# A change to a kernel

A Trainium2 kernel in raw Bass. Each change is traced through the code before it is run; then its result is given, and at the end why.

## The inputs

The reference program's inputs, by name, type and shape:

~~~text
x: float32 [100000, 128]
src: int32 [25000]
dst: int32 [25000]
edge_attr_50: float32 [25000, 50]
edge_weight: float32 [25000]
L0_gnn_W_n2m: float32 [128, 64]
L0_gnn_W_edge: float32 [50, 64]
L0_gnn_W_q: float32 [64, 64]
L0_gnn_b_q: float32 [64]
L0_gnn_W_k: float32 [64, 64]
L0_gnn_b_k: float32 [64]
L0_gnn_W_v: float32 [64, 64]
L0_gnn_b_v: float32 [64]
L0_gnn_W_e: float32 [64, 64]
L0_gnn_W_skip: float32 [64, 64]
L0_gnn_b_skip: float32 [64]
L0_gnn_W_beta: float32 [192, 1]
L0_gnn_W_m2n: float32 [64, 128]
L1_gnn_w1: float32 [128, 128]
L1_gnn_w2: float32 [128, 128]
L1_gnn_b: float32 [128]
~~~

## The kernel

This version passes the check below. Parts that the changes do not touch are left out, as marked.

~~~python
from contextlib import ExitStack
import concourse.bass as bass
from concourse import mybir
F32 = mybir.dt.float32
BF16 = mybir.dt.bfloat16
I32 = mybir.dt.int32
ALU = mybir.AluOpType
ACT = mybir.ActivationFunctionType
AX_X = mybir.AxisListType.X
P = 128
D = 128
DM = 64
R = 50
H = 4
C = DM // H
NJ = 4
GN = NJ * P
U = 4
EPS = 1e-5
TOP = 88.0
FAR = 1e38
NZ = 3
NP = 1
QSCALE = 1.0 / C ** 0.5
def wait(eng, sem, value):
    if not (isinstance(value, int) and value <= 0):
        eng.wait_ge(sem, value)
def live(k, lag, n):
    return not isinstance(k, int) or 0 <= k - lag < n
def back(k, u, it, lag):
    return k - lag, (u - lag) % U, it + (u - lag) // U
def uses(n, slot):
    return -(-(n - slot) // U)
def run_steps(eng, n, lag, step):
    first, whole = max(1, -(-lag // U)), (n - 1) // U
    for k in range(first * U):
        step(k, k % U, k // U)
    with eng.Fori(first, whole) as it:
        for u in range(U):
            step(it * U + u, u, it)
    for k in range(whole * U, n + lag):
        step(k, k % U, k // U)
def gnn_kernel(nc, x, xT, src, dst, ea, ew, w_n2mT, w_edgeT, w_q, b_q, w_k, b_k, w_v, b_v,
               w_e, w_skip, b_skip, w_beta, w_m2n, w_1, w_2, b_1, out):
    N = x.shape[0]
    E = src.shape[1]
    T = -(-E // (P * U)) * U
    EP = P * T
    G = -(-N // (GN * U)) * U
    assert G == T and G * GN - N < GN and EP - E < T
    VLAST = T - (EP - E)
    T2 = T // 2
    T4 = T // NJ
    h_tab = nc.dram_tensor("h_tab", (N, D), F32, kind="Internal").ap()
    hd_scr = nc.dram_tensor("hd_scr", (T2, P, 2 * D), F32, kind="Internal").ap()
    dst_tab = nc.dram_tensor("dst_s", (EP + 2, 1), I32, kind="Internal").ap()
    ea_s = nc.dram_tensor("ea_s", (EP, R), F32, kind="Internal").ap()
    ea_t = ea_s.rearrange("(p t) r -> p t r", p=P)
    src_tab = nc.dram_tensor("src_s", (E, 1), I32, kind="Internal").ap()
    ew_tab = nc.dram_tensor("ew_s", (E, 1), F32, kind="Internal").ap()
    dst_s, src_s, ew_s = (tab.rearrange("n a -> a n") for tab in (dst_tab, src_tab, ew_tab))
    with ExitStack() as ctx:
        def sb(name, shape, dt=F32):
            return ctx.enter_context(nc.sbuf_tensor(name, shape, dt))
        def sem(name):
            return ctx.enter_context(nc.semaphore(name))
        pt = ctx.enter_context(nc.psum_tensor("pt", [P, 2, 512], F32))
        pk = ctx.enter_context(nc.psum_tensor("pk", [P, 2, 512], F32))
        pd = ctx.enter_context(nc.psum_tensor("pd", [P, 2, NJ, 256], F32))
        pd_bank = pd[:, :, :, :].rearrange("p s (b j) n -> p s b (j n)", b=2)
        big = sb("big", [P, D * T])
        xdT_all = big[:, :].rearrange("p (t n) -> p t n", t=T)
        agg = xdT_all
        val = sb("val", [P, H, C, T])
        alpha = sb("alpha", [P, H, T])
        scan_buf = sb("scan_buf", [P, H * (4 * T + 1)])
        def scan_part(first, n):
            return scan_buf[:, H * first:H * (first + n)].rearrange("p (h t) -> p h t", h=H)
# ... lines 79 to 82 left out
        same = sb("same", [P, T])
# ... lines 84 to 91 left out
        ring_b = sb("ring_b", [P, U, D])
        pair = sb("pair", [P, 2, 2 * D])
# ... lines 94 to 100 left out
        o3 = sb("o3", [P, 2, 2 * DM])
        xg = sb("xg", [P, U, GN])
        xd2T = xg[:, :, 0:2 * D]
        hd2 = xg[:, :, 2 * D:4 * D]
        xgT = scan_buf[:, 0:U * GN].rearrange("p (u n) -> p u n", u=U)
        hpre = sb("hpre", [P, U, GN])
        hout_own = sb("hout", [P, 2, GN])
        hout = [hout_own[:, 0, :], hout_own[:, 1, :],
                scan_buf[:, U * GN:(U + 1) * GN], scan_buf[:, (U + 1) * GN:(U + 2) * GN]]
        idx2 = sb("idx2", [P, U, 2], I32)
        em = sb("em", [P, 2, NJ])
        ep = sb("ep", [P, 2, NJ])
        beta = sb("beta", [P, 2, NJ])
        stats = sb("stats", [P, U, NJ // 2, 2, 3])
        lv = sb("lv", [P, U, NJ // 2, 2])
        rs = sb("rs", [P, U, NJ // 2, 2])
        nb = sb("nb", [P, U, NJ // 2, 2])
        def rs_of(ju, i):
            return rs[:, ju, i // 2, i % 2:i % 2 + 1]
        def nb_of(ju, i):
            return nb[:, ju, i // 2, i % 2:i % 2 + 1]
        def mean_of(ju, i):
            return stats[:, ju, i // 2, i % 2, 1:2]
        ident = sb("ident", [P, P])
# ... lines 125 to 127 left out
        w_sx = sb("w_sx", [P, 2 * D + 1])
        r_o = sb("r_o", [P, 2, 2 * D + 1])
        r_c = sb("r_c", [DM, D + 1])
        ones3 = sb("ones3", [P, P], BF16)
        bias3 = sb("bias3", [P, 3 * D + 1], BF16)
        w1_sb = sb("w1_sb", [P, D])
        w2_sb = sb("w2_sb", [P, D])
        bias_x2 = bias3[:, 0:D + 1].rearrange("p (a n) -> p a n", a=1).to_broadcast([P, 2, D + 1])
        bias_z4 = bias3[:, 2 * D + 1:3 * D + 1].rearrange("p (a n) -> p a n", a=1).to_broadcast([P, NJ, D])
# ... lines 137 to 157 left out
        CH = EP // 8
# ... lines 159 to 174 left out
        S = {n: sem(n) for n in (
# ... lines 176 to 183 left out
            "agg_b2", "run_b2", "t_d2", "hT_d2", "mm_d2", "u_d2", "bn_d2", "lv_d2", "rs_d2", "out_d2", "na_d2",
            "ag_c", "t_c", "tc_c", "mm_c", "u_c", "bn_c", "lv_c", "rs_c", "z_c")}
        ring = {n: [sem(f"{n}{u}") for u in range(U)] for n in (
            "xs_in", "xd_in", "ea_in", "xg_in", "xgT_in", "h_st",
            "xl_in", "hd_st", "h_sc", "hs_in", "hg_in", "z_st", "hd_in", "z_sc")}
        last = T // U * 16
        n0 = N - GN
        def node0(g):
            return n0 if isinstance(g, int) and g == G - 1 else g * GN
        def rows_of(tab, g):
            b = node0(g)
            if isinstance(b, int):
                return tab[b:b + GN, :].rearrange("(p j) f -> p (j f)", j=NJ)
            return tab[bass.ds(b, GN), :].rearrange("(p j) f -> p (j f)", j=NJ)
        def store_group(eng, tab, st, j, ju):
            if isinstance(j, int) and j == G - 1:
                for q in range(U):
                    eng.wait_ge(ring[st][q], last - (16 if q == ju else 0))
            eng.dma_start(rows_of(tab, j), hout[ju]).then_inc(ring[st][ju], 16)
        block = ctx.enter_context(nc.Block())
        @block.sync
        def _(sp):
# ... lines 206 to 256 left out
            sp.wait_ge(S["mv_a"], T)
            sp.wait_ge(S["pre_d1"], G)
            def step_b1(k, u, it):
                if live(k, 0, T2):
                    wait(sp, S["mm_b1"], k - U + 1)
                    sp.dma_start(xd2T[:, u, :], (xdT_all[:, 2 * k:2 * k + 2, :] if isinstance(k, int)
                                 else xdT_all[:, bass.ds(k * 2, 2), :]).rearrange("p a n -> p (a n)"))\
                        .then_inc(ring["xl_in"][u], 16)
                if live(k, 5, T2):
                    j, ju, _ = back(k, u, it, 5)
                    wait(sp, S["h_b1"], j + 1)
                    wait(sp, S["na_b1"], j + 1)
                    sp.dma_start(hd_scr[j, :, :] if isinstance(j, int)
                                 else hd_scr[bass.ds(j, 1), :, :].rearrange("a p n -> (a p) n"),
                                 hd2[:, ju, :]).then_inc(ring["hd_st"][ju], 16)
            run_steps(sp, T2, 5, step_b1)
            def step_b2(k, u, it):
                if live(k, 0, G):
                    wait(sp, S["u_d2"], k - U + 1)
                    sp.dma_start(xg[:, u, :], rows_of(h_tab, k)).then_inc(ring["hg_in"][u], 16)
            for q in range(U):
                sp.wait_ge(ring["h_sc"][q], 32 * uses(T2, q))
                sp.wait_ge(ring["hd_st"][q], 16 * uses(T2, q))
            sp.wait_ge(S["mm_b1"], T2)
            run_steps(sp, G, 0, step_b2)
# ... lines 282 to 294 left out
        def _(gp):
# ... lines 296 to 352 left out
                    gp.tensor_copy(xdT_all[:, j, :], ring_c[:, j % 2, :]).then_inc(S["mv_a"], 1)
# ... lines 354 to 367 left out
            for q in range(U):
                gp.wait_ge(ring["h_st"][q], last)
            for k in range(T2):
                u = k % U
                gp.wait_ge(S["h_b1"], k + 1)
                gp.wait_ge(S["na_b1"], k + 1)
                for i in range(2):
                    gp.indirect_dma_start(out=h_tab[:, :],
                                          out_offset=bass.IndirectOffsetOnAxis(ap=sidx[:, 2 * k + i:2 * k + i + 1], axis=0),
                                          in_=hd2[:, u, i * D:(i + 1) * D], in_offset=None, bounds_check=top_row,
                                          oob_is_err=False).then_inc(ring["h_sc"][u], 16)
            for q in range(U):
                gp.wait_ge(ring["h_sc"][q], 32 * uses(T2, q))
# ... lines 381 to 407 left out
        def _(pe):
# ... lines 409 to 455 left out
            pe.transpose(pt[:, 1, 0:DM + H], cumT[0:DM + H, 0:P], ident[0:DM + H, 0:DM + H]).then_inc(S["sc_pe"], 1)
            pe.wait_ge(S["sc"], 6)
            def step_b1(k, u, it):
                if live(k, 0, T2):
                    wait(pe, S["os_b1"], k + 1)
                    wait(pe, S["oT_b1"], k - 1)
                    pe.transpose(pt[:, u % 2, 0:P], o3[:, u % 2, :], ident[:, :]).then_inc(S["t_b1"], 1)
                if live(k, 1, T2):
                    j, ju, itj = back(k, u, it, 1)
                    wait(pe, ring["xl_in"][ju], 16 * (itj + 1))
                    wait(pe, S["oT_b1"], j + 1)
                    wait(pe, S["pre_b1"], j - 1)
                    for i in range(2):
                        o = pd_bank[:, ju % 2, i, 0:2 * D + 1]
                        pe.matmul(o, ones3[:, :], bias3[:, 0:2 * D + 1], start=True, stop=False)
                        pe.matmul(o, xd2T[:, ju, i * D:(i + 1) * D], w_sx[:, :], start=False, stop=False)
                        mm = pe.matmul(o, ring_b[:, ju % 2, :], r_o[:, i, :], start=False, stop=True)
                    mm.then_inc(S["mm_b1"], 1)
            run_steps(pe, T2, 1, step_b1)
            pe.wait_ge(S["pre_b1"], T2)
            def step_b2(k, u, it):
                if live(k, 0, G):
                    wait(pe, ring["hg_in"][u], 16 * (it + 1))
                    wait(pe, S["hT_d2"], k - 1)
                    for j in range(NJ):
                        mm = pe.transpose(pt[:, u % 2, j * P:(j + 1) * P], xg[:, u, j * D:(j + 1) * D], ident[:, :])
                    mm.then_inc(S["t_d2"], 1)
                if live(k, 1, G):
                    g, gu, _ = back(k, u, it, 1)
                    wait(pe, S["hT_d2"], g + 1)
                    wait(pe, S["u_d2"], g - 1)
                    pe.matmul(pk[:, gu % 2, :].rearrange("p (j f) -> p j f", j=NJ), ones3[:, :], bias_z4,
                              start=True, stop=False)
                    for j in range(NJ):
                        mm = pe.matmul(pk[:, gu % 2, j * D:(j + 1) * D], xgT[:, gu % 2, j * P:(j + 1) * P],
                                       w1_sb[:, :], start=False, stop=j == NJ - 1)
                    mm.then_inc(S["mm_d2"], 1)
            run_steps(pe, G, 1, step_b2)
# ... lines 494 to 524 left out
        def inv_std(act, spread, per, log_v, r, mv_sem, lv_sem, rs_sem, j):
            wait(act, mv_sem, j + 1)
            act.activation(log_v, spread, ACT.Ln, bias=eps_c[:, 0:1], scale=per).then_inc(lv_sem, 1)
            wait(act, lv_sem, j + 1)
            act.activation(r, log_v, ACT.Exp, scale=-0.5).then_inc(rs_sem, 1)
        def exp_minus(act, e, logit, cl_sem, em_sem, j):
            act.activation(e, logit, ACT.Relu, bias=top_c[:, 0:1]).then_inc(cl_sem, 1)
            wait(act, cl_sem, j + 1)
            act.activation(e, e, ACT.Exp, bias=top_c[:, 0:1], scale=-1.0).then_inc(em_sem, 1)
# ... lines 534 to 536 left out
        def _(act):
# ... lines 538 to 550 left out
            def scale_rows(ju, n, first=0):
                for i in range(first, n):
                    ins = act.activation(hout[ju][:, i * D:(i + 1) * D], hpre[:, ju, i * D:(i + 1) * D],
                                         ACT.Identity, bias=nb_of(ju, i), scale=rs_of(ju, i))
                return ins
# ... lines 556 to 593 left out
            def step_b1(k, u, it):
                if live(k, 0, T2):
                    wait(act, S["t_b1"], k + 1)
                    wait(act, S["mm_b1"], k - 1)
                    act.activation(ring_b[:, u % 2, :], pt[:, u % 2, 0:P], ACT.Copy).then_inc(S["oT_b1"], 1)
                if live(k, 1, T2):
                    j, ju, _ = back(k, u, it, 1)
                    wait(act, S["mm_b1"], j + 1)
                    wait(act, S["pre_b1"], j - 1)
                    exp_minus(act, em[:, ju % 2, 0:2], pd_bank[:, ju % 2, :, D], S["cl_b1"], S["em_b1"], j)
                    act.activation(pair[:, ju % 2, :].rearrange("p (i f) -> p i f", i=2),
                                   pd_bank[:, ju % 2, :, D + 1:2 * D + 1], ACT.Copy).then_inc(S["xb_b1"], 1)
                if live(k, 4, T2):
                    j, ju, itj = back(k, u, it, 4)
                    wait(act, S["h_b1"], j + 1)
                    wait(act, ring["h_sc"][ju], 32 * itj)
                    wait(act, ring["hd_st"][ju], 16 * itj)
                    for i in range(NP):
                        ins = act.activation(hd2[:, ju, i * D:(i + 1) * D], hpre[:, ju, i * D:(i + 1) * D],
                                             ACT.Identity, bias=nb_of(ju, i), scale=rs_of(ju, i))
                    ins.then_inc(S["na_b1"], 1)
                if live(k, 2, T2):
                    j, ju, _ = back(k, u, it, 2)
                    inv_std(act, stats[:, ju, 0, :, 2], 1.0 / D, lv[:, ju, 0, :], rs[:, ju, 0, :],
                            S["bn_b1"], S["lv_b1"], S["rs_b1"], j)
            run_steps(act, T2, 4, step_b1)
            act.wait_ge(S["sc"], 6)
            def step_b2(k, u, it):
                if live(k, 0, G):
                    wait(act, S["t_d2"], k + 1)
                    wait(act, S["mm_d2"], k - 1)
                    act.activation(xgT[:, u % 2, :], pt[:, u % 2, :], ACT.Copy).then_inc(S["hT_d2"], 1)
                if live(k, 4, G):
                    j, ju, itj = back(k, u, it, 4)
                    wait(act, S["out_d2"], j + 1)
                    wait(act, ring["z_st"][ju], 16 * itj)
                    scale_rows(ju, NZ).then_inc(S["na_d2"], 1)
                if live(k, 5, G):
                    j, ju, _ = back(k, u, it, 5)
                    wait(act, S["na_d2"], j + 1)
                    store_group(act, out, "z_st", j, ju)
                if live(k, 2, G):
                    j, ju, _ = back(k, u, it, 2)
                    inv_std(act, stats[:, ju, :, :, 2], 1.0 / D, lv[:, ju, :, :], rs[:, ju, :, :],
                            S["bn_d2"], S["lv_d2"], S["rs_d2"], j)
            run_steps(act, T, 5, step_b2)
# ... lines 640 to 652 left out
        def _(dve):
            chain = [0]
            s_ch = sem("chain")
            def link(ins):
                chain[0] += 1
                ins.then_inc(s_ch, 1)
                dve.wait_ge(s_ch, chain[0])
# ... lines 660 to 677 left out
            dve.tensor_tensor(r_o[0:DM, 0, D:D + 1], beta_w[:, 0:1], beta_w[:, 2:3], ALU.add).then_inc(S["r_o"], 1)
# ... lines 679 to 740 left out
            def pair_stats(ju, pairs):
                for i in range(pairs):
                    two = hpre[:, ju, 2 * i * D:2 * (i + 1) * D].rearrange("p (j f) -> p f j", j=2)
                    ins = dve.bn_stats(stats[:, ju, i, :, :].rearrange("p j s -> p (j s)"), two)
                return ins
            def neg_mean(ju, pairs):
                return dve.scalar_tensor_tensor(out=nb[:, ju, 0:pairs, :], in0=stats[:, ju, 0:pairs, :, 1],
                                                scalar=-1.0, in1=rs[:, ju, 0:pairs, :], op0=ALU.mult, op1=ALU.mult)
            def normalise(to, pieces, ju, n, first=0):
                for i in range(first, n):
                    ins = dve.tensor_scalar(to(i), pieces(i), mean_of(ju, i), rs_of(ju, i),
                                            ALU.subtract, ALU.mult)
                return ins
# ... lines 754 to 797 left out
            dve.tensor_copy(sum_b[:, 0:H], pfar[:, T - 1:T].to_broadcast([P, H])).then_inc(S["sc"], 1)
# ... lines 799 to 836 left out
            dve.tensor_copy(sum_b[:, DM:DM + H], cdec[:, :, T - 1]).then_inc(S["sc"], 1)
# ... lines 838 to 861 left out
            def step_b1(k, u, it):
                if live(k, 0, T2):
                    wait(dve, S["t_b1"], k - 1)
                    dve.tensor_copy(o3[:, u % 2, :].rearrange("p (i h c) -> p h c i", i=2, h=H),
                                    val[:, :, :, 2 * k:2 * k + 2] if isinstance(k, int)
                                    else val[:, :, :, bass.ds(k * 2, 2)]).then_inc(S["os_b1"], 1)
                if live(k, 2, T2):
                    j, ju, _ = back(k, u, it, 2)
                    wait(dve, S["em_b1"], j + 1)
                    dve.tensor_scalar(ep[:, ju % 2, 0:2], em[:, ju % 2, 0:2], 1.0, None, ALU.add)\
                        .then_inc(S["ep_b1"], 1)
                    wait(dve, S["ep_b1"], j + 1)
                    dve.reciprocal(beta[:, ju % 2, 0:2], ep[:, ju % 2, 0:2]).then_inc(S["be_b1"], 1)
                    wait(dve, S["xb_b1"], j + 1)
                    wait(dve, S["h_b1"], j - U + 2)
                    wait(dve, S["na_b1"], j - U + 2)
                    wait(dve, S["be_b1"], j + 1)
                    for i in range(2):
                        ins = dve.scalar_tensor_tensor(out=hpre[:, ju, i * D:(i + 1) * D],
                                                       in0=pd_bank[:, ju % 2, i, 0:D], scalar=beta[:, ju % 2, i:i + 1],
                                                       in1=pair[:, ju % 2, i * D:(i + 1) * D],
                                                       op0=ALU.mult, op1=ALU.add)
                    ins.then_inc(S["pre_b1"], 1)
                    wait(dve, S["pre_b1"], j + 1)
                    pair_stats(ju, 1).then_inc(S["bn_b1"], 1)
                if live(k, 3, T2):
                    j, ju, itj = back(k, u, it, 3)
                    wait(dve, S["rs_b1"], j + 1)
                    neg_mean(ju, 1)
                    wait(dve, ring["h_sc"][ju], 32 * itj)
                    wait(dve, ring["hd_st"][ju], 16 * itj)
                    normalise(lambda i: hd2[:, ju, i * D:(i + 1) * D],
                              lambda i: hpre[:, ju, i * D:(i + 1) * D], ju, 2, NP).then_inc(S["h_b1"], 1)
            run_steps(dve, T2, 3, step_b1)
            dve.wait_ge(S["na_b1"], T2)
            dve.tensor_tensor_scan(psame[:, :], same[:, :], ones_t[:, :], 1.0, ALU.mult, ALU.mult)
            def step_b2(k, u, it):
                if live(k, 4, T) and (not isinstance(k, int) or k > 4):
                    j = k - 4
                    wait(dve, S["agg_b2"], j + 1)
                    wait(dve, S["run_b2"], j - 1)
                    if isinstance(j, int):
                        now, before, sk = agg[:, j, :], agg[:, j - 1, :], same[:, j:j + 1]
                    else:
                        now = agg[:, bass.ds(j, 1), :].rearrange("p a n -> p (a n)")
                        before = agg[:, bass.ds(j - 1, 1), :].rearrange("p a n -> p (a n)")
                        sk = same[:, bass.ds(j, 1)]
                    dve.scalar_tensor_tensor(out=now, in0=before, scalar=sk, in1=now, op0=ALU.mult, op1=ALU.add)\
                        .then_inc(S["run_b2"], 1)
                if live(k, 1, G):
                    j, ju, itj = back(k, u, it, 1)
                    wait(dve, S["out_d2"], j - U + 1)
                    wait(dve, S["na_d2"], j - U + 1)
                    wait(dve, S["mm_d2"], j + 1)
                    wait(dve, ring["hg_in"][ju], 16 * (itj + 1))
                    dve.scalar_tensor_tensor(out=hpre[:, ju, :], in0=pk[:, ju % 2, :], scalar=0.0,
                                             in1=xg[:, ju, :], op0=ALU.max, op1=ALU.add).then_inc(S["u_d2"], 1)
                if live(k, 3, G):
                    g, gu, itg = back(k, u, it, 3)
                    wait(dve, S["rs_d2"], g + 1)
                    neg_mean(gu, NJ // 2)
                    wait(dve, ring["z_st"][gu], 16 * itg)
                    normalise(lambda i: hout[gu][:, i * D:(i + 1) * D],
                              lambda i: hpre[:, gu, i * D:(i + 1) * D], gu, NJ, NZ).then_inc(S["out_d2"], 1)
                if live(k, 1, G):
                    wait(dve, S["u_d2"], j + 1)
                    pair_stats(ju, NJ // 2).then_inc(S["bn_d2"], 1)
            run_steps(dve, G, 5, step_b2)
# ... lines 930 to 932 left out
            dve.tensor_copy(sum_b, psame[:, T - 1:T].to_broadcast([P, D])).then_inc(S["sc"], 1)
# ... lines 934 to 966 left out
_OUT = ((100000, 128), "float32")
def kernel(**inputs):
# ... lines 969 to 975 left out
    whole = n // GN
# ... lines 977 to 989 left out
    args = {k: nc.dram_tensor(f"in_{k}", v.shape, _mybir.dt.from_np(v.dtype), kind="ExternalInput").ap()
            for k, v in arrays.items()}
    out = nc.dram_tensor("out_z", _OUT[0], _mybir.dt.from_np(_np.dtype(_OUT[1])), kind="ExternalOutput").ap()
# ... lines 993 to 996 left out
~~~

## The check

Each version is built for the chip and then run in the instruction-level simulator with its race detector on. The run must end, and the outputs must be finite and agree with the reference within bounds. A version can fail by a data race, a semaphore race, a deadlock, NaN or inf, wrong values, a read of memory that it has not written, or a refusal by the build. The simulator fills memory that was never written with NaN and refuses most reads of bytes that still belong to an earlier tile.

## Change 1, to the kernel above

~~~diff
--- before.py
+++ after.py
@@ -51,7 +51,9 @@
     VLAST = T - (EP - E)
     T2 = T // 2
     T4 = T // NJ
+    G1 = T2 // 2
     h_tab = nc.dram_tensor("h_tab", (N, D), F32, kind="Internal").ap()
+    h_two = nc.dram_tensor("h_two", (G1 * GN, D), F32, kind="Internal").ap()
     hd_scr = nc.dram_tensor("hd_scr", (T2, P, 2 * D), F32, kind="Internal").ap()
     dst_tab = nc.dram_tensor("dst_s", (EP + 2, 1), I32, kind="Internal").ap()
     ea_s = nc.dram_tensor("ea_s", (EP, R), F32, kind="Internal").ap()
@@ -100,10 +102,15 @@
         prod = sb("prod", [P, 2, DM])
         o3 = sb("o3", [P, 2, 2 * DM])
         xg = sb("xg", [P, U, GN])
-        xd2T = xg[:, :, 0:2 * D]
-        hd2 = xg[:, :, 2 * D:4 * D]
+        alpha_row = alpha[:, :, :].rearrange("p h t -> p (h t)")
+        hd2 = [alpha_row[:, 2 * D * i:2 * D * (i + 1)] for i in range(3)]             + [ring_b[:, 2:4, :].rearrange("p a f -> p (a f)")]
+        stats_b = sb("stats_b", [P, U, 2, 3])
+        lv_b = sb("lv_b", [P, U, 2])
+        rs_b = sb("rs_b", [P, U, 2])
+        nb_b = sb("nb_b", [P, U, 2])
         xgT = scan_buf[:, 0:U * GN].rearrange("p (u n) -> p u n", u=U)
         hpre = sb("hpre", [P, U, GN])
+        hpre_b = scan_buf[:, 2 * GN:4 * GN].rearrange("p (u n) -> p u n", u=U)
         hout_own = sb("hout", [P, 2, GN])
         hout = [hout_own[:, 0, :], hout_own[:, 1, :],
                 scan_buf[:, U * GN:(U + 1) * GN], scan_buf[:, (U + 1) * GN:(U + 2) * GN]]
@@ -181,11 +188,11 @@
             "sc", "sc_pe", "sc_act", "sc_pool",
             "os_b1", "t_b1", "oT_b1", "mm_b1", "cl_b1", "em_b1", "xb_b1", "ep_b1", "be_b1", "pre_b1", "bn_b1",
             "lv_b1", "rs_b1", "h_b1", "na_b1",
-            "agg_b2", "run_b2", "t_d2", "hT_d2", "mm_d2", "u_d2", "bn_d2", "lv_d2", "rs_d2", "out_d2", "na_d2",
+            "h_cp", "agg_b2", "run_b2", "t_d2", "hT_d2", "mm_d2", "u_d2", "bn_d2", "lv_d2", "rs_d2", "out_d2", "na_d2",
             "ag_c", "t_c", "tc_c", "mm_c", "u_c", "bn_c", "lv_c", "rs_c", "z_c")}
         ring = {n: [sem(f"{n}{u}") for u in range(U)] for n in (
             "xs_in", "xd_in", "ea_in", "xg_in", "xgT_in", "h_st",
-            "xl_in", "hd_st", "h_sc", "hs_in", "hg_in", "z_st", "hd_in", "z_sc")}
+            "hd_st", "h_sc", "hs_in", "hg_in", "z_st", "hd_in", "z_sc")}
         last = T // U * 16
         n0 = N - GN
         def node0(g):
@@ -200,6 +207,8 @@
                 for q in range(U):
                     eng.wait_ge(ring[st][q], last - (16 if q == ju else 0))
             eng.dma_start(rows_of(tab, j), hout[ju]).then_inc(ring[st][ju], 16)
+        def bank_of(g):
+            return (g - G1 + 1) % 2 if g >= G1 else 0
         block = ctx.enter_context(nc.Block())
         @block.sync
         def _(sp):
@@ -254,31 +263,34 @@
                     wait(sp, S["na_d1"], j + 1)
                     store_group(sp, h_tab, "h_st", j, ju)
             run_steps(sp, T, 5, step_a)
-            sp.wait_ge(S["mv_a"], T)
+            for q in range(U):
+                sp.wait_ge(ring["h_st"][q], last)
+            def load_h(g):
+                if g >= U:
+                    sp.wait_ge(S["u_d2"], g - U + 1)
+                if g == G1:
+                    for q in range(U):
+                        sp.wait_ge(ring["h_sc"][q], 32 * uses(T2, q))
+                sp.dma_start(xg[:, g % U, :], rows_of(h_two if g < G1 else h_tab, g)).then_inc(ring["hg_in"][g % U], 16)
+            for g in range(G1):
+                sp.dma_start(rows_of(h_two, g), rows_of(h_tab, g)).then_inc(S["h_cp"], 16)
+            sp.wait_ge(S["h_cp"], 16 * G1)
+            sp.wait_ge(S["mm_d1"], G)
             sp.wait_ge(S["pre_d1"], G)
-            def step_b1(k, u, it):
-                if live(k, 0, T2):
-                    wait(sp, S["mm_b1"], k - U + 1)
-                    sp.dma_start(xd2T[:, u, :], (xdT_all[:, 2 * k:2 * k + 2, :] if isinstance(k, int)
-                                 else xdT_all[:, bass.ds(k * 2, 2), :]).rearrange("p a n -> p (a n)"))\
-                        .then_inc(ring["xl_in"][u], 16)
-                if live(k, 5, T2):
-                    j, ju, _ = back(k, u, it, 5)
-                    wait(sp, S["h_b1"], j + 1)
-                    wait(sp, S["na_b1"], j + 1)
-                    sp.dma_start(hd_scr[j, :, :] if isinstance(j, int)
-                                 else hd_scr[bass.ds(j, 1), :, :].rearrange("a p n -> (a p) n"),
-                                 hd2[:, ju, :]).then_inc(ring["hd_st"][ju], 16)
-            run_steps(sp, T2, 5, step_b1)
-            def step_b2(k, u, it):
-                if live(k, 0, G):
-                    wait(sp, S["u_d2"], k - U + 1)
-                    sp.dma_start(xg[:, u, :], rows_of(h_tab, k)).then_inc(ring["hg_in"][u], 16)
+            for g in range(U):
+                load_h(g)
+            for s in range(T2 + 5):
+                j, g = s - 5, s // 2 + 2
+                if j >= 0:
+                    sp.wait_ge(S["h_b1"], j + 1)
+                    sp.wait_ge(S["na_b1"], j + 1)
+                    sp.dma_start(hd_scr[j, :, :], hd2[j % U]).then_inc(ring["hd_st"][j % U], 16)
+                if s % 2 == 1 and U <= g < G1:
+                    load_h(g)
+            for g in range(G1, G):
+                load_h(g)
             for q in range(U):
-                sp.wait_ge(ring["h_sc"][q], 32 * uses(T2, q))
                 sp.wait_ge(ring["hd_st"][q], 16 * uses(T2, q))
-            sp.wait_ge(S["mm_b1"], T2)
-            run_steps(sp, G, 0, step_b2)
             for q in range(T4):
                 u = q % U
                 if q < U:
@@ -367,6 +379,7 @@
                              ALU.mult).then_inc(S["sc_pool"], 1)
             for q in range(U):
                 gp.wait_ge(ring["h_st"][q], last)
+            gp.wait_ge(S["h_cp"], 16 * G1)
             for k in range(T2):
                 u = k % U
                 gp.wait_ge(S["h_b1"], k + 1)
@@ -374,7 +387,7 @@
                 for i in range(2):
                     gp.indirect_dma_start(out=h_tab[:, :],
                                           out_offset=bass.IndirectOffsetOnAxis(ap=sidx[:, 2 * k + i:2 * k + i + 1], axis=0),
-                                          in_=hd2[:, u, i * D:(i + 1) * D], in_offset=None, bounds_check=top_row,
+                                          in_=hd2[u][:, i * D:(i + 1) * D], in_offset=None, bounds_check=top_row,
                                           oob_is_err=False).then_inc(ring["h_sc"][u], 16)
             for q in range(U):
                 gp.wait_ge(ring["h_sc"][q], 32 * uses(T2, q))
@@ -455,42 +468,55 @@
             pe.wait_ge(S["sc"], 5)
             pe.transpose(pt[:, 1, 0:DM + H], cumT[0:DM + H, 0:P], ident[0:DM + H, 0:DM + H]).then_inc(S["sc_pe"], 1)
             pe.wait_ge(S["sc"], 6)
-            def step_b1(k, u, it):
-                if live(k, 0, T2):
-                    wait(pe, S["os_b1"], k + 1)
-                    wait(pe, S["oT_b1"], k - 1)
-                    pe.transpose(pt[:, u % 2, 0:P], o3[:, u % 2, :], ident[:, :]).then_inc(S["t_b1"], 1)
-                if live(k, 1, T2):
-                    j, ju, itj = back(k, u, it, 1)
-                    wait(pe, ring["xl_in"][ju], 16 * (itj + 1))
-                    wait(pe, S["oT_b1"], j + 1)
-                    wait(pe, S["pre_b1"], j - 1)
-                    for i in range(2):
-                        o = pd_bank[:, ju % 2, i, 0:2 * D + 1]
-                        pe.matmul(o, ones3[:, :], bias3[:, 0:2 * D + 1], start=True, stop=False)
-                        pe.matmul(o, xd2T[:, ju, i * D:(i + 1) * D], w_sx[:, :], start=False, stop=False)
-                        mm = pe.matmul(o, ring_b[:, ju % 2, :], r_o[:, i, :], start=False, stop=True)
-                    mm.then_inc(S["mm_b1"], 1)
-            run_steps(pe, T2, 1, step_b1)
-            pe.wait_ge(S["pre_b1"], T2)
-            def step_b2(k, u, it):
-                if live(k, 0, G):
-                    wait(pe, ring["hg_in"][u], 16 * (it + 1))
-                    wait(pe, S["hT_d2"], k - 1)
-                    for j in range(NJ):
-                        mm = pe.transpose(pt[:, u % 2, j * P:(j + 1) * P], xg[:, u, j * D:(j + 1) * D], ident[:, :])
-                    mm.then_inc(S["t_d2"], 1)
-                if live(k, 1, G):
-                    g, gu, _ = back(k, u, it, 1)
-                    wait(pe, S["hT_d2"], g + 1)
-                    wait(pe, S["u_d2"], g - 1)
-                    pe.matmul(pk[:, gu % 2, :].rearrange("p (j f) -> p j f", j=NJ), ones3[:, :], bias_z4,
-                              start=True, stop=False)
-                    for j in range(NJ):
-                        mm = pe.matmul(pk[:, gu % 2, j * D:(j + 1) * D], xgT[:, gu % 2, j * P:(j + 1) * P],
-                                       w1_sb[:, :], start=False, stop=j == NJ - 1)
-                    mm.then_inc(S["mm_d2"], 1)
-            run_steps(pe, G, 1, step_b2)
+            def b1_turn(k):
+                pe.wait_ge(S["os_b1"], k + 1)
+                if k > 0:
+                    pe.wait_ge(S["oT_b1"], k)
+                pe.transpose(pt[:, 1, 0:P], o3[:, k % 2, :], ident[:, :]).then_inc(S["t_b1"], 1)
+            def b1_product(j):
+                pe.wait_ge(S["oT_b1"], j + 1)
+                if j > 1:
+                    pe.wait_ge(S["pre_b1"], j - 1)
+                for i in range(2):
+                    o = pd_bank[:, j % 2, i, 0:2 * D + 1]
+                    pe.matmul(o, ones3[:, :], bias3[:, 0:2 * D + 1], start=True, stop=False)
+                    pe.matmul(o, xdT_all[:, 2 * j + i, :], w_sx[:, :], start=False, stop=False)
+                    mm = pe.matmul(o, ring_b[:, j % 2, :], r_o[:, i, :], start=False, stop=True)
+                mm.then_inc(S["mm_b1"], 1)
+            def d2_turn(g):
+                pe.wait_ge(ring["hg_in"][g % U], 16 * (g // U + 1))
+                if g == G1:
+                    pe.wait_ge(S["oT_b1"], T2)
+                elif 0 < g <= G1 + 1:
+                    pe.wait_ge(S["hT_d2"], g if g < G1 else g - 1)
+                elif g > 0:
+                    pe.wait_ge(S["hT_d2"], g - 1)
+                for i in range(NJ):
+                    mm = pe.transpose(pt[:, bank_of(g), i * P:(i + 1) * P], xg[:, g % U, i * D:(i + 1) * D], ident[:, :])
+                mm.then_inc(S["t_d2"], 1)
+            def d2_product(g):
+                pe.wait_ge(S["hT_d2"], g + 1)
+                if g > 1:
+                    pe.wait_ge(S["u_d2"], g - 1)
+                pe.matmul(pk[:, g % 2, :].rearrange("p (j f) -> p j f", j=NJ), ones3[:, :], bias_z4,
+                          start=True, stop=False)
+                for i in range(NJ):
+                    mm = pe.matmul(pk[:, g % 2, i * D:(i + 1) * D], xgT[:, g % 2, i * P:(i + 1) * P],
+                                   w1_sb[:, :], start=False, stop=i == NJ - 1)
+                mm.then_inc(S["mm_d2"], 1)
+            for s in range(T2 + 1):
+                if s < T2:
+                    b1_turn(s)
+                if s > 0:
+                    b1_product(s - 1)
+                if s % 2 == 0 and s < T2:
+                    d2_turn(s // 2)
+                    if s > 0:
+                        d2_product(s // 2 - 1)
+            for g in range(G1, G + 1):
+                if g < G:
+                    d2_turn(g)
+                d2_product(g - 1)
             pe.wait_ge(S["u_d2"], G)
             pe.wait_ge(S["sc"], 7)
             pe.transpose(pt[:, 0, 0:P], sum_a, ident[:, :])
@@ -591,52 +617,73 @@
             act.wait_ge(S["sc"], 3)
             act.activation(decay[:, :, :], decay[:, :, :], ACT.Exp).then_inc(S["sc_act"], 1)
             act.activation(alpha[:, :, :], alpha[:, :, :], ACT.Exp).then_inc(S["sc_act"], 1)
-            def step_b1(k, u, it):
-                if live(k, 0, T2):
-                    wait(act, S["t_b1"], k + 1)
-                    wait(act, S["mm_b1"], k - 1)
-                    act.activation(ring_b[:, u % 2, :], pt[:, u % 2, 0:P], ACT.Copy).then_inc(S["oT_b1"], 1)
-                if live(k, 1, T2):
-                    j, ju, _ = back(k, u, it, 1)
-                    wait(act, S["mm_b1"], j + 1)
-                    wait(act, S["pre_b1"], j - 1)
-                    exp_minus(act, em[:, ju % 2, 0:2], pd_bank[:, ju % 2, :, D], S["cl_b1"], S["em_b1"], j)
-                    act.activation(pair[:, ju % 2, :].rearrange("p (i f) -> p i f", i=2),
-                                   pd_bank[:, ju % 2, :, D + 1:2 * D + 1], ACT.Copy).then_inc(S["xb_b1"], 1)
-                if live(k, 4, T2):
-                    j, ju, itj = back(k, u, it, 4)
-                    wait(act, S["h_b1"], j + 1)
-                    wait(act, ring["h_sc"][ju], 32 * itj)
-                    wait(act, ring["hd_st"][ju], 16 * itj)
-                    for i in range(NP):
-                        ins = act.activation(hd2[:, ju, i * D:(i + 1) * D], hpre[:, ju, i * D:(i + 1) * D],
-                                             ACT.Identity, bias=nb_of(ju, i), scale=rs_of(ju, i))
-                    ins.then_inc(S["na_b1"], 1)
-                if live(k, 2, T2):
-                    j, ju, _ = back(k, u, it, 2)
-                    inv_std(act, stats[:, ju, 0, :, 2], 1.0 / D, lv[:, ju, 0, :], rs[:, ju, 0, :],
+            def b1_evict(k):
+                act.wait_ge(S["t_b1"], k + 1)
+                if k > 1:
+                    act.wait_ge(S["mm_b1"], k - 1)
+                act.activation(ring_b[:, k % 2, :], pt[:, 1, 0:P], ACT.Copy).then_inc(S["oT_b1"], 1)
+            def b1_gate(j):
+                act.wait_ge(S["mm_b1"], j + 1)
+                if j > 1:
+                    act.wait_ge(S["pre_b1"], j - 1)
+                exp_minus(act, em[:, j % 2, 0:2], pd_bank[:, j % 2, :, D], S["cl_b1"], S["em_b1"], j)
+                act.activation(pair[:, j % 2, :].rearrange("p (i f) -> p i f", i=2),
+                               pd_bank[:, j % 2, :, D + 1:2 * D + 1], ACT.Copy).then_inc(S["xb_b1"], 1)
+            def b1_rows(j):
+                ju = j % U
+                act.wait_ge(S["h_b1"], j + 1)
+                if j >= U:
+                    act.wait_ge(ring["h_sc"][ju], 32 * (j // U))
+                    act.wait_ge(ring["hd_st"][ju], 16 * (j // U))
+                for i in range(NP):
+                    ins = act.activation(hd2[ju][:, i * D:(i + 1) * D], hpre_b[:, ju, i * D:(i + 1) * D],
+                                         ACT.Identity, bias=nb_b[:, ju, i:i + 1], scale=rs_b[:, ju, i:i + 1])
+                ins.then_inc(S["na_b1"], 1)
+            def d2_evict(g):
+                act.wait_ge(S["t_d2"], g + 1)
+                if g > 1:
+                    act.wait_ge(S["mm_d2"], g - 1)
+                act.activation(xgT[:, g % 2, :], pt[:, bank_of(g), :], ACT.Copy).then_inc(S["hT_d2"], 1)
+            def d2_rows(g):
+                act.wait_ge(S["out_d2"], g + 1)
+                if g >= U:
+                    act.wait_ge(ring["z_st"][g % U], 16 * (g // U))
+                scale_rows(g % U, NZ).then_inc(S["na_d2"], 1)
+            def d2_store(g):
+                act.wait_ge(S["na_d2"], g + 1)
+                store_group(act, out, "z_st", g, g % U)
+            def d2_spread(g):
+                inv_std(act, stats[:, g % U, :, :, 2], 1.0 / D, lv[:, g % U, :, :], rs[:, g % U, :, :],
+                        S["bn_d2"], S["lv_d2"], S["rs_d2"], g)
+            act.wait_ge(S["sc"], 6)
+            for s in range(T2 + 4):
+                if s < T2:
+                    b1_evict(s)
+                if 0 <= s - 1 < T2:
+                    b1_gate(s - 1)
+                if 0 <= s - 4:
+                    b1_rows(s - 4)
+                if 0 <= s - 2 < T2:
+                    j = s - 2
+                    inv_std(act, stats_b[:, j % U, :, 2], 1.0 / D, lv_b[:, j % U, :], rs_b[:, j % U, :],
                             S["bn_b1"], S["lv_b1"], S["rs_b1"], j)
-            run_steps(act, T2, 4, step_b1)
-            act.wait_ge(S["sc"], 6)
-            def step_b2(k, u, it):
-                if live(k, 0, G):
-                    wait(act, S["t_d2"], k + 1)
-                    wait(act, S["mm_d2"], k - 1)
-                    act.activation(xgT[:, u % 2, :], pt[:, u % 2, :], ACT.Copy).then_inc(S["hT_d2"], 1)
-                if live(k, 4, G):
-                    j, ju, itj = back(k, u, it, 4)
-                    wait(act, S["out_d2"], j + 1)
-                    wait(act, ring["z_st"][ju], 16 * itj)
-                    scale_rows(ju, NZ).then_inc(S["na_d2"], 1)
-                if live(k, 5, G):
-                    j, ju, _ = back(k, u, it, 5)
-                    wait(act, S["na_d2"], j + 1)
-                    store_group(act, out, "z_st", j, ju)
-                if live(k, 2, G):
-                    j, ju, _ = back(k, u, it, 2)
-                    inv_std(act, stats[:, ju, :, :, 2], 1.0 / D, lv[:, ju, :, :], rs[:, ju, :, :],
-                            S["bn_d2"], S["lv_d2"], S["rs_d2"], j)
-            run_steps(act, T, 5, step_b2)
+                g = s // 2
+                if s < T2 and s % 2 == 0:
+                    d2_evict(g)
+                    if g >= 4:
+                        d2_rows(g - 4)
+                    if g >= 5:
+                        d2_store(g - 5)
+                elif s < T2 and g >= 2:
+                    d2_spread(g - 2)
+            for g in range(G1, G + 5):
+                if g < G:
+                    d2_evict(g)
+                if g - 4 < G:
+                    d2_rows(g - 4)
+                d2_store(g - 5)
+                if g - 2 < G:
+                    d2_spread(g - 2)
             for k in range(T4 + 3):
                 if k < T4:
                     u = k % 2
@@ -859,74 +906,100 @@
                                         .to_broadcast([P, C, T]), ALU.mult)
             ins.then_inc(S["sc"], 1)
             dve.wait_ge(S["sc"], 6)
-            def step_b1(k, u, it):
-                if live(k, 0, T2):
-                    wait(dve, S["t_b1"], k - 1)
-                    dve.tensor_copy(o3[:, u % 2, :].rearrange("p (i h c) -> p h c i", i=2, h=H),
-                                    val[:, :, :, 2 * k:2 * k + 2] if isinstance(k, int)
-                                    else val[:, :, :, bass.ds(k * 2, 2)]).then_inc(S["os_b1"], 1)
-                if live(k, 2, T2):
-                    j, ju, _ = back(k, u, it, 2)
-                    wait(dve, S["em_b1"], j + 1)
-                    dve.tensor_scalar(ep[:, ju % 2, 0:2], em[:, ju % 2, 0:2], 1.0, None, ALU.add)\
-                        .then_inc(S["ep_b1"], 1)
-                    wait(dve, S["ep_b1"], j + 1)
-                    dve.reciprocal(beta[:, ju % 2, 0:2], ep[:, ju % 2, 0:2]).then_inc(S["be_b1"], 1)
-                    wait(dve, S["xb_b1"], j + 1)
-                    wait(dve, S["h_b1"], j - U + 2)
-                    wait(dve, S["na_b1"], j - U + 2)
-                    wait(dve, S["be_b1"], j + 1)
-                    for i in range(2):
-                        ins = dve.scalar_tensor_tensor(out=hpre[:, ju, i * D:(i + 1) * D],
-                                                       in0=pd_bank[:, ju % 2, i, 0:D], scalar=beta[:, ju % 2, i:i + 1],
-                                                       in1=pair[:, ju % 2, i * D:(i + 1) * D],
-                                                       op0=ALU.mult, op1=ALU.add)
-                    ins.then_inc(S["pre_b1"], 1)
-                    wait(dve, S["pre_b1"], j + 1)
-                    pair_stats(ju, 1).then_inc(S["bn_b1"], 1)
-                if live(k, 3, T2):
-                    j, ju, itj = back(k, u, it, 3)
-                    wait(dve, S["rs_b1"], j + 1)
-                    neg_mean(ju, 1)
-                    wait(dve, ring["h_sc"][ju], 32 * itj)
-                    wait(dve, ring["hd_st"][ju], 16 * itj)
-                    normalise(lambda i: hd2[:, ju, i * D:(i + 1) * D],
-                              lambda i: hpre[:, ju, i * D:(i + 1) * D], ju, 2, NP).then_inc(S["h_b1"], 1)
-            run_steps(dve, T2, 3, step_b1)
-            dve.wait_ge(S["na_b1"], T2)
             dve.tensor_tensor_scan(psame[:, :], same[:, :], ones_t[:, :], 1.0, ALU.mult, ALU.mult)
-            def step_b2(k, u, it):
-                if live(k, 4, T) and (not isinstance(k, int) or k > 4):
-                    j = k - 4
-                    wait(dve, S["agg_b2"], j + 1)
-                    wait(dve, S["run_b2"], j - 1)
-                    if isinstance(j, int):
-                        now, before, sk = agg[:, j, :], agg[:, j - 1, :], same[:, j:j + 1]
-                    else:
-                        now = agg[:, bass.ds(j, 1), :].rearrange("p a n -> p (a n)")
-                        before = agg[:, bass.ds(j - 1, 1), :].rearrange("p a n -> p (a n)")
-                        sk = same[:, bass.ds(j, 1)]
-                    dve.scalar_tensor_tensor(out=now, in0=before, scalar=sk, in1=now, op0=ALU.mult, op1=ALU.add)\
-                        .then_inc(S["run_b2"], 1)
-                if live(k, 1, G):
-                    j, ju, itj = back(k, u, it, 1)
-                    wait(dve, S["out_d2"], j - U + 1)
-                    wait(dve, S["na_d2"], j - U + 1)
-                    wait(dve, S["mm_d2"], j + 1)
-                    wait(dve, ring["hg_in"][ju], 16 * (itj + 1))
-                    dve.scalar_tensor_tensor(out=hpre[:, ju, :], in0=pk[:, ju % 2, :], scalar=0.0,
-                                             in1=xg[:, ju, :], op0=ALU.max, op1=ALU.add).then_inc(S["u_d2"], 1)
-                if live(k, 3, G):
-                    g, gu, itg = back(k, u, it, 3)
-                    wait(dve, S["rs_d2"], g + 1)
-                    neg_mean(gu, NJ // 2)
-                    wait(dve, ring["z_st"][gu], 16 * itg)
-                    normalise(lambda i: hout[gu][:, i * D:(i + 1) * D],
-                              lambda i: hpre[:, gu, i * D:(i + 1) * D], gu, NJ, NZ).then_inc(S["out_d2"], 1)
-                if live(k, 1, G):
-                    wait(dve, S["u_d2"], j + 1)
-                    pair_stats(ju, NJ // 2).then_inc(S["bn_d2"], 1)
-            run_steps(dve, G, 5, step_b2)
+            def b1_gather_o(k):
+                if k > 1:
+                    dve.wait_ge(S["t_b1"], k - 1)
+                dve.tensor_copy(o3[:, k % 2, :].rearrange("p (i h c) -> p h c i", i=2, h=H),
+                                val[:, :, :, 2 * k:2 * k + 2]).then_inc(S["os_b1"], 1)
+            def b1_mix(j):
+                ju = j % U
+                dve.wait_ge(S["em_b1"], j + 1)
+                dve.tensor_scalar(ep[:, j % 2, 0:2], em[:, j % 2, 0:2], 1.0, None, ALU.add).then_inc(S["ep_b1"], 1)
+                dve.wait_ge(S["ep_b1"], j + 1)
+                dve.reciprocal(beta[:, j % 2, 0:2], ep[:, j % 2, 0:2]).then_inc(S["be_b1"], 1)
+                dve.wait_ge(S["xb_b1"], j + 1)
+                if j >= U:
+                    dve.wait_ge(S["h_b1"], j - U + 1)
+                    dve.wait_ge(S["na_b1"], j - U + 1)
+                dve.wait_ge(S["be_b1"], j + 1)
+                for i in range(2):
+                    ins = dve.scalar_tensor_tensor(out=hpre_b[:, ju, i * D:(i + 1) * D], in0=pd_bank[:, j % 2, i, 0:D],
+                                                   scalar=beta[:, j % 2, i:i + 1],
+                                                   in1=pair[:, j % 2, i * D:(i + 1) * D], op0=ALU.mult, op1=ALU.add)
+                ins.then_inc(S["pre_b1"], 1)
+                dve.wait_ge(S["pre_b1"], j + 1)
+                dve.bn_stats(stats_b[:, ju, :, :].rearrange("p j s -> p (j s)"),
+                             hpre_b[:, ju, :].rearrange("p (j f) -> p f j", j=2)).then_inc(S["bn_b1"], 1)
+            def b1_rows(j):
+                ju = j % U
+                dve.wait_ge(S["rs_b1"], j + 1)
+                dve.scalar_tensor_tensor(out=nb_b[:, ju, :], in0=stats_b[:, ju, :, 1], scalar=-1.0, in1=rs_b[:, ju, :],
+                                         op0=ALU.mult, op1=ALU.mult)
+                if j >= U:
+                    dve.wait_ge(ring["h_sc"][ju], 32 * (j // U))
+                    dve.wait_ge(ring["hd_st"][ju], 16 * (j // U))
+                for i in range(NP, 2):
+                    ins = dve.tensor_scalar(hd2[ju][:, i * D:(i + 1) * D], hpre_b[:, ju, i * D:(i + 1) * D],
+                                            stats_b[:, ju, i, 1:2], rs_b[:, ju, i:i + 1], ALU.subtract, ALU.mult)
+                ins.then_inc(S["h_b1"], 1)
+            def run_sum(t):
+                dve.wait_ge(S["agg_b2"], t + 1)
+                if t > 1:
+                    dve.wait_ge(S["run_b2"], t - 1)
+                if t > 0:
+                    dve.scalar_tensor_tensor(out=agg[:, t, :], in0=agg[:, t - 1, :], scalar=same[:, t:t + 1],
+                                             in1=agg[:, t, :], op0=ALU.mult, op1=ALU.add).then_inc(S["run_b2"], 1)
+            def d2_relu(j):
+                ju = j % U
+                if j >= U:
+                    dve.wait_ge(S["out_d2"], j - U + 1)
+                    dve.wait_ge(S["na_d2"], j - U + 1)
+                dve.wait_ge(S["mm_d2"], j + 1)
+                dve.wait_ge(ring["hg_in"][ju], 16 * (j // U + 1))
+                dve.scalar_tensor_tensor(out=hpre[:, ju, :], in0=pk[:, j % 2, :], scalar=0.0, in1=xg[:, ju, :],
+                                         op0=ALU.max, op1=ALU.add).then_inc(S["u_d2"], 1)
+            def d2_rows(g):
+                gu = g % U
+                dve.wait_ge(S["rs_d2"], g + 1)
+                neg_mean(gu, NJ // 2)
+                if g >= U:
+                    dve.wait_ge(ring["z_st"][gu], 16 * (g // U))
+                normalise(lambda i: hout[gu][:, i * D:(i + 1) * D],
+                          lambda i: hpre[:, gu, i * D:(i + 1) * D], gu, NJ, NZ).then_inc(S["out_d2"], 1)
+            def d2_stats(j):
+                dve.wait_ge(S["u_d2"], j + 1)
+                pair_stats(j % U, NJ // 2).then_inc(S["bn_d2"], 1)
+            for s in range(T2 + 3):
+                if s < T2:
+                    b1_gather_o(s)
+                if 0 <= s - 2 < T2:
+                    b1_mix(s - 2)
+                if 0 <= s - 3:
+                    b1_rows(s - 3)
+                g = s // 2
+                if s < T2 and s % 2 == 0 and g >= 2:
+                    d2_stats(g - 2)
+                elif s < T2 and s % 2 == 1:
+                    if g >= 1:
+                        d2_relu(g - 1)
+                    if g >= 3:
+                        d2_rows(g - 3)
+            d2_stats(G1 - 2)
+            done = 0
+            for g in range(G1, G + 3):
+                ready = min(T, max(0, T * (g - G1) // (G - G1) - 6))
+                for t in range(done, ready):
+                    run_sum(t)
+                done = max(done, ready)
+                if g - 1 < G:
+                    d2_relu(g - 1)
+                if g - 3 < G:
+                    d2_rows(g - 3)
+                if g - 1 < G:
+                    d2_stats(g - 1)
+            for t in range(done, T):
+                run_sum(t)
             dve.wait_ge(S["na_d2"], G)
             dve.wait_ge(S["run_b2"], T - 1)
             dve.tensor_copy(sum_a, agg[:, T - 1, :])
~~~

### Trace

1. The diff, in order.
 - Setup: `G1 = T2 // 2` and DRAM `h_two`. `hd2` becomes a list over `alpha` and `ring_b[:, 2:4]`. `stats_b`, `lv_b`, `rs_b`, `nb_b` are new, and `hpre_b` is laid on `scan_buf`.
 - Semaphores: `h_cp` is added and the ring `xl_in` removed. `bank_of` picks the `pt` bank.
 - SP: `h_tab` is copied to `h_two`, then loads of `xg` run among stores to `hd_scr`. The waits on `mv_a` and `mm_b1` go.
 - Pool: waits `h_cp` before its scatters.
 - PE: b1 and d2 are interleaved, and `xdT_all` is read directly.
 - ACT: the same interleaving.
 - DVE: the same. The `psame` scan moves ahead of b1, and `run_sum` is paced over g from G1 up.

2. Constants. N = 100000 gives G = 49·4 = 196 = T, T2 = 98, G1 = 49, T4 = 49, `last` = 784. `h_two` has 25088 rows. `rows_of(h_two, g)` for g = 48 ends exactly at 25088, and `node0` departs from g·512 only at g = 195, so no access is out of bounds.

3. Overlays. `alpha_row` holds H·T = 784 floats and three slots use 0..767. `ring_b` slots 2 and 3 give 256 floats, while b1 uses only `ring_b[:, k % 2, :]`. In `scan_buf` (3140 floats) `xgT[:, g % 2]` uses 0..1023, `hpre_b` 1024..2047, `hout[2]` and `hout[3]` 2048..3071. These are disjoint. New private bytes are 48 floats, 192 B per partition; the total cannot be formed.

4. Is stale data in those overlays still wanted? DVE passes `dve.wait_ge(S["sc"], 6)` before any b1 write, and ACT waits `sc` 6 before writing `xgT` or `ring_b`. Any later reader of `alpha`, and the home of `psame`, lie in omitted lines. `psame` is written before `hpre_b` now; were it in floats 1024..2047 it would be overwritten. No printed line puts it there. This stays open as a risk.

5. Does reading `h_two`, a copy from before the scatter, change values? The copy waits for every `h_st` at 784, so it holds the plain node results. The scatter replaces only destination rows. The rings `hd_in` and `z_sc` indicate that destination rows are computed again from `hd_scr` and scattered afterwards, and d2 does not use aggregates at all, so its values for those rows are provisional. Rows outside the scatter are equal in both tables. That reading relies partly on omitted lines, but the names and the zero-aggregate form of d2 agree with it.

6. DRAM order. Pool has `gp.wait_ge(S["h_cp"], 16 * G1)`, so the scatter starts after all 49 copies finish. Sharing one semaphore among the copies is sound because only the full 784 is waited for; the Trainium skill (DMA: Bandwidth & Descriptors) warns only about intermediate counts. Loads with g ≥ 49 follow `h_sc` at `32 * uses(T2, q)` for each q. Loads with g < 49 touch `h_two` only, after `h_cp`.

7. The `mv_a` wait. SP used to wait `mv_a` = T and hand the data on through `xl_in`. PE now reads `xdT_all[:, 2 * j + i, :]` with no printed wait on `mv_a`. Is there another path? Pool issues the copies, later an instruction with `sc_pool`, and PE waits `sc` 6. Whether `sc_pool` reaches `sc` 6 is in omitted DVE lines. The copies belong to the edge phase, and the softmax data behind `sc` come after it. It is a possible race, not a shown one.

8. WAR on `big`: Pool reaches the agg stage after all `h_sc`. Each `h_sc` follows `h_b1`, which follows `pre_b1`, `em_b1` and `mm_b1`, so PE's reads are over.

9. PSUM. b1 uses `pt[:, 1]`: turn k waits `oT_b1` k. d2 with g < 49 uses bank 0 and waits `hT_d2` g. At g = 49, `bank_of` = 1 and the wait is `oT_b1` 98, the last b1 eviction. At g = 50, bank 0 was last used by g = 48, and the wait is `hT_d2` ≥ 49. At g = 51, bank 1 by g = 49, wait 50. `pk` alternates with `u_d2` g−1. `pd` keeps `pre_b1` j−1 and `xb_b1`. No bank is shared at once.

10. Deadlock, step s = 10 on each engine. PE `b1_turn(10)` needs `os_b1` 11 (first in DVE step 10) and `oT_b1` 10 (ACT step 9). `b1_product(9)` needs `pre_b1` 8, mix(7), DVE step 9. `d2_turn(5)` needs `hT_d2` 5, ACT step 8, and load 5. SP issues load 5 at its s = 7, after `u_d2` 2, `d2_relu(1)` at DVE step 5, and after hd store j = 2 (DVE step 5, ACT step 6). ACT `b1_rows(6)` needs DVE step 9; `inv_std(8)` needs mix(8) in DVE step 10, which needs `em_b1` from ACT step 9. `d2_rows(1)` needs `out_d2` 2, DVE step 9. Every wait points to an earlier step or an earlier place in the same step.

11. DVE step 11: `d2_relu(4)` needs `mm_d2` 5 from PE step 10, `out_d2` 1 from DVE step 7, and `na_d2` 1 from ACT step 8. `d2_rows(2)` needs `rs_d2` 3, `d2_spread(2)` at ACT step 9, fed by `d2_stats(2)` at DVE step 8. It closes.

12. Hand-over. PE ends b1 at s = 98 with product(97); d2 turns reached 48 and products 47. PE goes on with turn(49), product(48). ACT reached evict 48, rows 44, store 43, spread 46, and continues with evict(49), rows(45), store(44), spread(47). DVE reached relu 47, rows 45, stats 46, then `d2_stats(G1 - 2)` = 47, then relu(48), rows(46), stats(48). No index is skipped or doubled. evict(49) waits for load 49, which needs all scatters; DVE rows(97) is at s = 100 and ACT rows(97) at s = 101, both before the tail. SP loads 4..48 at s = 5..93.

13. Ends: store(195) at g = 200 with `store_group` asking q = 3 for 768. `run_sum` gives T−1 increments, matching `dve.wait_ge(S["run_b2"], T - 1)`; t = 0 only waits. The first sums come a few groups after g = 49, when Pool already has its scatters done, and their lag cannot block Pool by any printed wait.

14. Ring reuse. `hd2[ju]` is rewritten after `h_sc` 32·(j//U) and `hd_st` 16·(j//U). `hpre_b` and `nb_b` wait `h_b1` and `na_b1` j−3. `rs_b` is rewritten only after `bn_b1`, behind `h_b1`. `xg` is reloaded after `u_d2`, and first after `mm_d1` and `pre_d1` at G. Does an omitted Pool gather land in `ring_b` slots 2, 3 while SP still stores `hd2[3]`? Pool's printed waits cover `h_sc` but not `hd_st`; the gather's buffer is not printed.

15. Weighing. All printed counts, banks and handovers agree, and no certain fault is found. The riskiest new access is PE's direct read of `xdT_all`, which rests on the path through `sc` 6 (`pe.wait_ge(S["sc"], 6)`); next come the overlays on `alpha`, `ring_b` and `scan_buf`. If one fails, a data race is the likeliest form. The forecast is a pass.

Verdict before the run: it passes the check (chance of passing: 73 in 100).

### Result

The version passed the check.

## Why change 1 passed

A near version failed with a data race:

~~~text
RaceCondition: Single-core race (core 0)
WRITE(h_tab) without proper synchronization with prior op READ(h_tab) that updates hg_in2 to 16, but this WRITE only waited on hg_in2 >= 0. Both are SDMA packets (numbered per (queue, engine) ring, over the whole run, in the order their producers registered them): prior is packets on HWDGE queue of SP (qSPDynamicHW) engines 0,1,2,3,4,5,6,7,8,9,10,11,12,13,14,15 (#819 on engine 0); current is packet #392 on SWDGE queue 0 (qPoolDynamic) engine 0: different DMA queues, and nothing but a waited semaphore orders packets across queues. Remedy: wait the earlier DMA's semaphore before issuing the late [cut]
[cut]
~~~

From that version to this one:

~~~diff
--- before.py
+++ after.py
@@ -54,4 +54,5 @@
     G1 = T2 // 2
     h_tab = nc.dram_tensor("h_tab", (N, D), F32, kind="Internal").ap()
+    h_two = nc.dram_tensor("h_two", (G1 * GN, D), F32, kind="Internal").ap()
     hd_scr = nc.dram_tensor("hd_scr", (T2, P, 2 * D), F32, kind="Internal").ap()
     dst_tab = nc.dram_tensor("dst_s", (EP + 2, 1), I32, kind="Internal").ap()
@@ -188,5 +189,5 @@
             "os_b1", "t_b1", "oT_b1", "mm_b1", "cl_b1", "em_b1", "xb_b1", "ep_b1", "be_b1", "pre_b1", "bn_b1",
             "lv_b1", "rs_b1", "h_b1", "na_b1",
-            "agg_b2", "run_b2", "t_d2", "hT_d2", "mm_d2", "u_d2", "bn_d2", "lv_d2", "rs_d2", "out_d2", "na_d2",
+            "h_cp", "agg_b2", "run_b2", "t_d2", "hT_d2", "mm_d2", "u_d2", "bn_d2", "lv_d2", "rs_d2", "out_d2", "na_d2",
             "ag_c", "t_c", "tc_c", "mm_c", "u_c", "bn_c", "lv_c", "rs_c", "z_c")}
         ring = {n: [sem(f"{n}{u}") for u in range(U)] for n in (
@@ -268,5 +269,11 @@
                 if g >= U:
                     sp.wait_ge(S["u_d2"], g - U + 1)
-                sp.dma_start(xg[:, g % U, :], rows_of(h_tab, g)).then_inc(ring["hg_in"][g % U], 16)
+                if g == G1:
+                    for q in range(U):
+                        sp.wait_ge(ring["h_sc"][q], 32 * uses(T2, q))
+                sp.dma_start(xg[:, g % U, :], rows_of(h_two if g < G1 else h_tab, g)).then_inc(ring["hg_in"][g % U], 16)
+            for g in range(G1):
+                sp.dma_start(rows_of(h_two, g), rows_of(h_tab, g)).then_inc(S["h_cp"], 16)
+            sp.wait_ge(S["h_cp"], 16 * G1)
             sp.wait_ge(S["mm_d1"], G)
             sp.wait_ge(S["pre_d1"], G)
@@ -279,7 +286,7 @@
                     sp.wait_ge(S["na_b1"], j + 1)
                     sp.dma_start(hd_scr[j, :, :], hd2[j % U]).then_inc(ring["hd_st"][j % U], 16)
-                if s % 2 == 1 and U <= g < G1 + 2:
+                if s % 2 == 1 and U <= g < G1:
                     load_h(g)
-            for g in range(G1 + 2, G):
+            for g in range(G1, G):
                 load_h(g)
             for q in range(U):
@@ -373,4 +380,5 @@
             for q in range(U):
                 gp.wait_ge(ring["h_st"][q], last)
+            gp.wait_ge(S["h_cp"], 16 * G1)
             for k in range(T2):
                 u = k % U
~~~

The easiest place to break is DRAM `h_tab`. The d2 loads now run during b1, while Pool scatters new rows into the same table. In the near version `load_h` read `rows_of(h_tab, g)` for every g, and the printed Pool waits before the scatter were only `ring["h_st"]`, `h_b1` and `na_b1`.

The message names that pair: a READ(h_tab) on SP's queue that updates `hg_in2` to 16, which is the first load into slot 2, `load_h(2)`. The scatter on `qPoolDynamic` had waited only for `hg_in2 >= 0`. The rule is in the message and on the DMA skill page: only a waited completion semaphore orders DMAs on different queues.

This version reads `h_two` for g < 49. The only early SP reads of `h_tab` after the `h_st` waits are therefore the 49 copies, and Pool's `gp.wait_ge(S["h_cp"], 16 * G1)` waits for their full total of 784. SP waits for the same total before it loads `h_two`. From g = 49 on, loads read `h_tab` only after `ring["h_sc"][q]` reaches `32 * uses(T2, q)`, so all 196 scatters have landed. No printed SP access of `h_tab` meets a scatter unordered in either direction. That the copied rows give right outputs is shown by the simulator's comparison; no run on a chip is shown.

The trace in hindsight. The forecast was right. Step 6 decided it: it orders copies before scatters and scatters before the loads with g ≥ 49. Step 15 ranked the direct read of `xdT_all` as riskier, and no printed run shows a fault there. Steps 4, 7 and 14 left doubts on omitted lines: the home of `psame`, the path from `mv_a` to `sc` 6, and the Pool gather's buffer. The pass settles these for the simulator and its race detector only. Step 5 inferred from ring names that scattered rows are computed again; the pass fits that but does not show the mechanism. Steps 10 and 11 sampled the steady state rather than every step, and the pass confirms that the simulated run ended.

To carry over. When loads of a DRAM table are moved ahead of, or beside, an indirect scatter into it from another queue, check both directions: which waited semaphore ends every earlier read before the scatter, and which ends every scatter before the later reads. If the early reads go to a copy, check that the scatter waits for the copies' full count.
